# A change to a kernel

A Trainium2 kernel in raw Bass. Each change is traced through the code before it is run; then its result is given, and at the end why.

## The inputs

From the reference program:

~~~python
kernel_name = 'mk_conv_preact_d1_conv_nchw128_r4_928f8c'
_drawn_inputs = setup_inputs
def setup_inputs(seed: int=0):
    np.random.seed(seed)
    _w = jnp.asarray
    def _rec_inputs():
        import jax
        import jax.numpy as jnp
        _gk = jax.random.key(seed)
        x = -7.109e-05 + 0.9999 * jax.random.normal(jax.random.fold_in(_gk, 1), (8, 32, 64, 64), jnp.float32)
        return x
    x = _rec_inputs()
    def _L0_conv_setup():
        import jax, jax.numpy as jnp
        import numpy as np
        B, C, H, W = (8, 32, 64, 64)
        KERNELS = [1, 3, 5]
        def _dwconv(x, w, k):
            return jax.lax.conv_general_dilated(x, w, window_strides=(1, 1), padding=[(k // 2, k // 2), (k // 2, k // 2)], dimension_numbers=('NCHW', 'OIHW', 'NCHW'), feature_group_count=x.shape[1])
        key = jax.random.key(seed)
        ks = jax.random.split(key, 5)
        x = jax.random.normal(ks[0], (B, C, H, W), jnp.float32)
        w1 = jax.random.normal(ks[1], (4 * C, 1, 1, 1), jnp.float32) * 0.2
        w3 = jax.random.normal(ks[2], (4 * C, 1, 3, 3), jnp.float32) * 0.1
        w5 = jax.random.normal(ks[3], (4 * C, 1, 5, 5), jnp.float32) * 0.05
        w_proj = jax.random.normal(ks[4], (4 * C, 12 * C, 1, 1), jnp.float32) * 0.02
        return {'x': x, 'w1': w1, 'w3': w3, 'w5': w5, 'w_proj': w_proj}
    _L0_conv_all = _L0_conv_setup()
    _L0_conv_in = {k: v for k, v in _L0_conv_all.items() if k in ('w1', 'w3', 'w5', 'w_proj')}
    del _L0_conv_all
    return {'x': x, 'L0_conv_w1': _L0_conv_in['w1'], 'L0_conv_w3': _L0_conv_in['w3'], 'L0_conv_w5': _L0_conv_in['w5'], 'L0_conv_w_proj': _L0_conv_in['w_proj']}
def setup_inputs(seed=0):
    import zlib
    import numpy as np
    out = dict(_drawn_inputs(seed))
    spreads = {}
    factors = {}
    for name, (base, spread) in spreads.items():
        noise = np.random.default_rng([zlib.crc32(name.encode()), seed]).standard_normal(out[name].shape)
        drawn = base * np.exp(spread * noise) if base else spread * noise
        out[name] = jnp.asarray(drawn.astype(out[name].dtype))
    for name, factor in factors.items():
        out[name] = (out[name] * factor).astype(out[name].dtype)
    return out
~~~

## The kernel

This version passes the check below.

~~~python
from contextlib import ExitStack
import concourse.bass as bass
from concourse import mybir
ALU = mybir.AluOpType
ACT = mybir.ActivationFunctionType
F32 = mybir.dt.float32
F32R = mybir.dt.float32r
B, C, H, W = 8, 32, 64, 64
PH, PW = H // 2, W // 2
P = 4 * C
HALF = P // 2
PAIRS = B // 2
EPS = 1e-5
BANK_ROWS = 512 // PW
BANKS = PH // BANK_ROWS
PITCH = PW + 2
G_ROWS = PH + 4
G_SIZE = G_ROWS * PITCH + 4
S_SIZE = PH * PITCH + 4
INNER = [(0, -1), (0, 1)] + [(dy, dx) for dy in (-1, 1) for dx in (-1, 0, 1)] + [(0, 0)]
RING = [(dy, dx) for dy in range(-2, 3) for dx in range(-2, 3) if max(abs(dy), abs(dx)) == 2]
POOL_TAPS = [(0, 2), (-2, -2), (-2, 2), (2, -2), (2, 2), (-2, -1), (2, 1), (-1, -2)]
POOL_N = [6, 6, 6, 6, 7, 7, 7, 8]
POOL_OF = [POOL_TAPS[:n] for n in POOL_N]
DVE_FIRST = (0, -2)
DVE_OF = [[DVE_FIRST] + [t for t in RING if t not in POOL_OF[b] + [DVE_FIRST]]
          for b in range(B)]
N_INNER = len(INNER)
N_PROD = [len(taps) - 1 for taps in POOL_OF]
PROD_SIZE = max((PH - abs(dy)) * (PW - abs(dx)) for taps in POOL_OF for dy, dx in taps[1:])
LATE = tuple(range(8))
N_PADS = 7
PRODS = 10
TOP = BANK_ROWS + 1
WARM = (7, 2, 2, 9)
CHUNK = 3
CHUNKS = N_INNER // CHUNK
ACT_SCALED = 6
PARTS = 4
STATS = 12
COLS = 2 + PAIRS - 1
SUMS = 3
SLOTS = 4
HELD = 3
AREAS = 3
ADD_X_AT = {(b + AREAS, 0): b for b in range(B - AREAS)}
ADD_X_AT[(7, 4)] = 5
RING_AFTER_HIGH = {2: 0, 3: 1, 4: 2, 5: 3, 6: 4, 7: 6}
COMBINE_AT = {(0, 8): (1, 1, 2), (1, 0): (2, 2, PAIRS)}
RING_AFTER_WLO = {6: 5}
NEXT_IMAGE_AT = 3
INV_STD_AT = {(0, 2): (3, 2, 3), (1, 2): (4, 3, COLS)}
def products_before(b):
    return sum(N_PROD[:b])
def steps_before(b):
    return sum(len(DVE_OF[n]) - 1 for n in range(b))
def w5_col(tap):
    return (tap[0] + 2) * 5 + tap[1] + 2
W3_AT, W1_AT = 25, 34
N_COEF = 35
def w3_col(tap):
    return W3_AT + (tap[0] + 1) * 3 + tap[1] + 1
def span(d, lo, hi):
    return max(lo, -d), min(hi, PH - d)
def build(nc, x, w1, w3, w5, wp, out):
    with ExitStack() as ctx:
        def sb(name, shape, dt):
            return ctx.enter_context(nc.sbuf_tensor(name, shape, dt))
        def ps(name, shape):
            return ctx.enter_context(nc.psum_tensor(name, shape, F32))
        def sem(name):
            return ctx.enter_context(nc.semaphore(name))
        X = sb("X", [P, PAIRS, PH, W], F32)
        Y = sb("Y", [P, 2, PH, PW, 2], F32)
        G = sb("G", [P, SLOTS, G_SIZE], F32)
        HI = sb("HI", [P, SLOTS, S_SIZE], F32R)
        LO = sb("LO", [P, SLOTS, S_SIZE], F32R)
        RING_SUM = sb("RING_SUM", [P, SUMS, PH, PW], F32)
        PROD = sb("PROD", [P, PRODS, PROD_SIZE], F32)
        F = sb("F", [P, 2, PH * PW], F32)
        wp_sb = sb("wp_sb", [P, 3 * P], F32)
        w_sb = sb("w_sb", [P, N_COEF], F32)
        coef = sb("coef", [P, N_COEF], F32)
        wpT = sb("wpT", [P, 3, P], F32)
        weff = sb("weff", [P, N_INNER, P], F32)
        whi = sb("whi", [P, N_INNER, P], F32R)
        wlo = sb("wlo", [P, N_INNER, P], F32R)
        ident = sb("ident", [P, P], F32)
        ident_ph = sb("ident_ph", [P, P], F32)
        same = sb("same", [P, P], F32)
        mask = sb("mask", [P, PARTS], F32)
        XS = sb("XS", [P, 2, PH * PW], F32)
        stp = sb("stp", [P, 2, STATS], F32)
        spread = sb("spread", [P, 2, PARTS, STATS], F32)
        wp_ph = sb("wp_ph", [P, 3, P], F32)
        avg = sb("avg", [P, P], F32)
        mean = sb("mean", [P, PAIRS], F32)
        mhalf = sb("mhalf", [P, COLS], F32)
        st = sb("st", [P, PAIRS, 4, 6], F32)
        agg = sb("agg", [P, PAIRS, 2], F32)
        agg1 = sb("agg1", [P, 2, 2], F32)
        dev = sb("dev", [P, PAIRS], F32)
        dev2 = sb("dev2", [P, PAIRS], F32)
        vare = sb("vare", [P, COLS], F32)
        rstd = sb("rstd", [P, COLS], F32)
        nbias = sb("nbias", [P, COLS], F32)
        YP = ps("YP", [P, AREAS, PH * PW])
        ACC = ps("ACC", [P, PH, PW])
        WT_PS, SMALL = YP[:, 2, 0:512], YP[:, 2, 512:1024]
        COEF_PS = SMALL[:, 200:200 + N_COEF]
        SPREAD_PS = [YP[:, 1, 512 * n:512 * n + PARTS * STATS] for n in range(2)]
        COMB = [bank[:, 400:400 + 2 * PAIRS].rearrange("p (t s) -> p t s", s=2) for bank in (SMALL, SMALL, WT_PS, WT_PS)]
        x_loaded = [None] + [sem(f"x_loaded{t}") for t in range(1, PAIRS)]
        image_loaded = [sem(f"image_loaded{b}") for b in range(2)]
        xs_loaded = [sem(f"xs_loaded{n}") for n in range(3)]
        wp_loaded, w_loaded = sem("wp_loaded"), sem("w_loaded")
        coef_ready, coef_copied = sem("coef_ready"), sem("coef_copied")
        stat_const, part_stats, spread_done = sem("stat_const"), sem("part_stats"), sem("spread_done")
        spread_summed, agg1_done = sem("spread_summed"), sem("agg1_done")
        low_zero = sem("low_zero")
        const_step, pads_zero = sem("const_step"), sem("pads_zero")
        permuted, hi_top, hi_bottom = sem("permuted"), sem("hi_top"), sem("hi_bottom")
        wt_ready, wpT_ready = sem("wt_ready"), sem("wpT_ready")
        pool_scaled = sem("pool_scaled")
        w5_scaled, weff_step = sem("w5_scaled"), sem("weff_step")
        whi_ready, wlo_ready = sem("whi_ready"), sem("wlo_ready")
        bn_done, agg_done, comb_done = sem("bn_done"), sem("agg_done"), sem("comb_done")
        stat_step, rstd_done, stats_ready = sem("stat_step"), sem("rstd_done"), sem("stats_ready")
        mean_copied, dev_ready, dev2_ready = sem("mean_copied"), sem("dev_ready"), sem("dev2_ready")
        g_ready, hi_ready = sem("g_ready"), sem("hi_ready")
        neg_ready = sem("neg_ready")
        lo_ready = [sem(f"lo_ready{b}") for b in range(B)]
        first_prod, prod_ready, prod_added = sem("first_prod"), sem("prod_ready"), sem("prod_added")
        acc_step, late_done, f_ready = sem("acc_step"), sem("late_done"), sem("f_ready")
        last_bank = sem("last_bank")
        inner_done, conv_done, y_copied = sem("inner_done"), sem("conv_done"), sem("y_copied")
        half_added, last_added, stored = sem("half_added"), sem("last_added"), sem("stored")
        row_added = [sem(f"row_added{b}") for b in range(B - 2)]
        def image(tile, b, at, rows):
            size = rows * PITCH
            return tile[:, b % SLOTS, at:at + size].rearrange("p (r c) -> p r c", c=PITCH)
        def g_image(b, r0=0, r1=PH):
            return image(G, b, (2 + r0) * PITCH, r1 - r0)[:, :, 2:PITCH]
        def g_tap(b, tap, full=False):
            dy, dx = tap
            v = image(G, b, (2 + dy) * PITCH + 2 + dx, PH)[:, :, 0:PW]
            (r0, r1), (c0, c1) = ((0, PH), (0, PW)) if full else (span(dy, 0, PH), span(dx, 0, PW))
            return v[:, r0:r1, c0:c1]
        def part(tile, tap):
            (r0, r1), (c0, c1) = span(tap[0], 0, PH), span(tap[1], 0, PW)
            return tile[:, r0:r1, c0:c1]
        def prod(b, k):
            (r0, r1), (c0, c1) = span(POOL_OF[b][k + 1][0], 0, PH), span(POOL_OF[b][k + 1][1], 0, PW)
            return PROD[:, (products_before(b) + k) % PRODS, 0:(r1 - r0) * (c1 - c0)].rearrange("p (r c) -> p r c", c=c1 - c0)
        def s_image(tile, b, r0=0, r1=PH):
            return image(tile, b, r0 * PITCH, r1 - r0)[:, :, 2:PITCH]
        def of5(tap):
            return coef[:, w5_col(tap):w5_col(tap) + 1]
        block = ctx.enter_context(nc.Block())
        def col(b):
            return b if b < 2 else b // 2 + 1
        def load_image(eng, b, s):
            for i in range(2):
                p0 = HALF * (b % 2) + C * i
                src = x[b].rearrange("c (h i) w -> i c h w", i=2)[i]
                eng.dma_start(X[p0:p0 + C, b // 2, :, :], src).then_inc(s, 16)
        def load_parts(eng, b, c0, c1, s):
            src = x[b].rearrange("c (k r) w -> (c k) (r w)", k=PARTS)
            eng.dma_start(XS[:, b, c0:c1], src[:, c0:c1]).then_inc(s, 16)
        def store_rows(eng, b, i, r0, r1):
            p0 = HALF * (b % 2) + C * i
            dst = out[b].rearrange("c (h i) w -> i c h w", i=2)[i]
            eng.dma_start(dst[:, r0:r1, :], X[p0:p0 + C, b // 2, r0:r1, :]).then_inc(stored, 16)
        @block.sync
        def _(sp):
            load_parts(sp, 0, 0, 512, xs_loaded[0])
            load_parts(sp, 0, 512, 1024, xs_loaded[1])
            load_image(sp, 0, image_loaded[0])
            load_parts(sp, 1, 0, 1024, xs_loaded[2])
            load_image(sp, 1, image_loaded[1])
            for b in range(2, B):
                load_image(sp, b, x_loaded[b // 2])
            def store(b, r0, r1):
                for i in range(2):
                    store_rows(sp, b, i, r0, r1)
            for b in range(B - 2):
                sp.wait_ge(row_added[b], 16)
                store(b, 0, PH)
            for half in range(2):
                sp.wait_ge(half_added, half + 1)
                store(B - 2, half * BANK_ROWS, (half + 1) * BANK_ROWS)
            for half in range(2):
                sp.wait_ge(last_added, 2 * half + 2)
                store_rows(sp, B - 1, 0, half * BANK_ROWS, (half + 1) * BANK_ROWS)
            sp.wait_ge(stored, 16 * (2 * B + 4))
        @block.gpsimd
        def _(pool):
            pool.memset(ident[:, :], 0.0).then_inc(const_step, 1)
            pool.memset(avg[:, :], 0.0).then_inc(const_step, 1)
            pool.wait_ge(const_step, 2)
            pool.affine_select(out=ident[:, :], in_=ident[:, :], compare_op=ALU.not_equal, fill=1.0,
                               base=0, pattern=[[-1, P]], channel_multiplier=1).then_inc(const_step, 1)
            pool.affine_select(out=avg[:, :], in_=avg[:, :], compare_op=ALU.not_equal, fill=0.5,
                               base=0, pattern=[[-1, P]], channel_multiplier=1).then_inc(const_step, 1)
            pool.memset(same[:, :], 0.0).then_inc(stat_const, 1)
            for k in range(PARTS):
                pool.wait_ge(stat_const, k + 1)
                v = same[:, :].rearrange("p (n c) -> p n c", c=C)
                pool.affine_select(out=v, in_=v, compare_op=ALU.not_equal, fill=1.0, base=-k,
                                   pattern=[[0, P // C], [-PARTS, C]], channel_multiplier=1).then_inc(stat_const, 1)
            a = avg[:, :].rearrange("p (b i c) -> p b i c", b=2, i=2)
            for i in range(2):
                pool.wait_ge(const_step, 4 + i)
                pool.affine_select(out=a[:, :, i, :], in_=a[:, :, i, :], compare_op=ALU.not_equal, fill=0.5,
                                   base=-C * (1 - i), pattern=[[-HALF, 2], [-1, C]],
                                   channel_multiplier=1).then_inc(const_step, 1)
            pool.memset(mhalf[:, :], -0.5).then_inc(const_step, 1)
            def inv_std(n, a, b):
                pool.wait_ge(const_step, 7)
                pool.wait_ge(stat_step, n)
                pool.tensor_tensor(rstd[:, a:b], vare[:, a:b], mhalf[:, a:b], ALU.pow).then_inc(rstd_done, 1)
            def low_image(b):
                pool.wait_ge(hi_ready, b + 1)
                if b == 0:
                    pool.wait_ge(hi_top, 2)
                    pool.wait_ge(hi_bottom, 1)
                    pool.wait_ge(g_ready, 2)
                    pool.wait_ge(pads_zero, N_PADS)
                    pool.tensor_tensor(s_image(LO, b), g_image(b), s_image(HI, b).bitcast(F32),
                                       ALU.subtract).then_inc(lo_ready[0], 1)
                else:
                    pool.wait_ge(pads_zero, N_PADS)
                    pool.wait_ge(neg_ready, b)
                    at, size = 2 * PITCH + 2, PH * PITCH - 2
                    pool.dma_start(LO[:, b % SLOTS, 2:2 + size], G[:, b % SLOTS, at:at + size],
                                   accum_op=ALU.add).then_inc(lo_ready[b], 16)
            def sum_products(b):
                pool.wait_ge(first_prod, b + 1)
                for k in range(N_PROD[b]):
                    if k == NEXT_IMAGE_AT and b + 1 < B:
                        low_image(b + 1)
                    pool.wait_ge(prod_ready, products_before(b) + k + 1)
                    if k > 0:
                        pool.wait_ge(prod_added, products_before(b) + k)
                    dst = part(RING_SUM[:, b % SUMS, :, :], POOL_OF[b][k + 1])
                    pool.tensor_tensor(dst, dst, prod(b, k), ALU.add).then_inc(prod_added, 1)
                    if (b, k) in ADD_X_AT:
                        add_x(ADD_X_AT[b, k])
                    if (b, k) in INV_STD_AT:
                        inv_std(*INV_STD_AT[b, k])
            def add_x(b):
                p0, t = HALF * (b % 2), b // 2
                pool.wait_ge(y_copied, 2 * (b + 1))
                pool.dma_start(X[p0:p0 + HALF, t, :, :].rearrange("p h w -> p (h w)"),
                               Y[p0:p0 + HALF, t % 2, :, :, :].rearrange("p h w j -> p (h w j)"),
                               accum_op=ALU.add).then_inc(row_added[b], 16)
            inv_std(1, 0, 1)
            pool.wait_ge(wpT_ready, 1)
            pool.wait_ge(coef_copied, 1)
            for n in range(ACT_SCALED, N_INNER):
                pool.tensor_scalar(weff[:, n, :], wpT[:, 2, :], of5(INNER[n]), None, ALU.mult).then_inc(pool_scaled, 1)
            pool.wait_ge(whi_ready, CHUNKS)
            for k in range(CHUNKS):
                taps = slice(k * CHUNK, (k + 1) * CHUNK)
                pool.tensor_tensor(wlo[:, taps, :], weff[:, taps, :],
                                   whi[:, taps, :].bitcast(F32), ALU.subtract).then_inc(wlo_ready, 1)
                if k == 0:
                    pool.wait_ge(part_stats, 5)
                    pool.tensor_tensor(spread[:, 1, :, :], stp[:, 1, None, :].to_broadcast([P, PARTS, STATS]),
                                       mask[:, :, None].to_broadcast([P, PARTS, STATS]), ALU.mult).then_inc(spread_done, 1)
            low_image(0)
            inv_std(2, 1, 2)
            for b in range(B):
                sum_products(b)
            pool.wait_ge(y_copied, 2 * (B - 1))
            for half in range(2):
                rows = slice(half * BANK_ROWS, (half + 1) * BANK_ROWS)
                xr = X[0:HALF, PAIRS - 1, rows, :].rearrange("p h w -> p (h w)")
                yr = Y[0:HALF, (PAIRS - 1) % 2, rows, :, :].rearrange("p h w j -> p (h w j)")
                pool.tensor_tensor(xr, xr, yr, ALU.add).then_inc(half_added, 1)
        @block.scalar
        def _(act):
            act.dma_start(wp_sb[:, :], wp.rearrange("o c a b -> o (c a b)")).then_inc(wp_loaded, 16)
            act.dma_start(w_sb[:, 0:W3_AT], w5.rearrange("c a h w -> c (a h w)")).then_inc(w_loaded, 16)
            act.dma_start(w_sb[:, W3_AT:W1_AT], w3.rearrange("c a h w -> c (a h w)")).then_inc(w_loaded, 16)
            act.dma_start(w_sb[:, W1_AT:N_COEF], w1.rearrange("c a h w -> c (a h w)")).then_inc(w_loaded, 16)
            def copy_wpT(k):
                act.activation(wpT[:, k, :].rearrange("p (j i o) -> p j i o", j=2, i=2),
                               WT_PS[:, k * P:(k + 1) * P].rearrange("p (i j o) -> p j i o", j=2, i=2),
                               ACT.Copy).then_inc(wpT_ready, 1)
            act.wait_ge(wt_ready, 1)
            copy_wpT(2)
            act.wait_ge(coef_ready, 1)
            act.activation(coef[:, :], COEF_PS, ACT.Copy).then_inc(coef_copied, 1)
            copy_wpT(1)
            act.wait_ge(wpT_ready, 1)
            act.wait_ge(coef_copied, 1)
            def scale_w5(n0, n1):
                for n in range(n0, n1):
                    act.activation(weff[:, n, :], wpT[:, 2, :], ACT.Copy,
                                   scale=of5(INNER[n])).then_inc(w5_scaled, 1)
            scale_w5(0, CHUNK)
            def high_half(r0, r1, j, done):
                src = X[0:HALF, 0, r0:r1, :].rearrange("p h (w j) -> p h w j", j=2)[:, :, :, j]
                act.activation(s_image(HI, 0, r0, r1)[HALF * j:HALF * (j + 1)], src, ACT.Identity,
                               bias=nbias[0:HALF, 0:1], scale=rstd[0:HALF, 0:1]).then_inc(done, 1)
            def normalise(b, r0, r1, done):
                if b >= SLOTS:
                    act.wait_ge(f_ready, b - SLOTS + 1)
                    act.wait_ge(lo_ready[b - SLOTS], 16 if b > SLOTS else 1)
                t, p0 = b // 2, HALF * (b % 2)
                rows = X[p0:p0 + HALF, t, r0:r1, :].rearrange("p h (w j) -> p h w j", j=2)
                for j in range(2):
                    act.activation(g_image(b, r0, r1)[HALF * j:HALF * (j + 1)], rows[:, :, :, j], ACT.Identity,
                                   bias=nbias[p0:p0 + HALF, col(b):col(b) + 1],
                                   scale=rstd[p0:p0 + HALF, col(b):col(b) + 1]).then_inc(done, 1)
            def split(b):
                act.wait_ge(g_ready, 2 * b + 2)
                if b >= SLOTS:
                    act.wait_ge(inner_done, b - SLOTS + 1)
                act.activation(s_image(HI, b), g_image(b), ACT.Copy).then_inc(hi_ready, 1)
                act.wait_ge(hi_ready, b + 1)
                act.activation(s_image(LO, b), s_image(HI, b).bitcast(F32), ACT.Copy,
                               scale=-1.0).then_inc(neg_ready, 1)
            def copy_y(b):
                act.wait_ge(conv_done, b + 1)
                if b >= 4:
                    act.wait_ge(row_added[b - 4], 16)
                p0 = HALF * (b % 2)
                for j in range(2):
                    act.activation(Y[p0:p0 + HALF, b // 2 % 2, :, :, j],
                                   YP[HALF * j:HALF * (j + 1), b % AREAS, :].rearrange("p (h w) -> p h w", w=PW),
                                   ACT.Copy).then_inc(y_copied, 1)
            def products(b):
                if b - SUMS in LATE:
                    act.wait_ge(f_ready, b - SUMS + 1)
                elif b > SUMS:
                    act.wait_ge(acc_step, steps_before(b - SUMS) + 1)
                act.activation(RING_SUM[:, b % SUMS, :, :], g_tap(b, POOL_OF[b][0], True), ACT.Copy,
                               scale=of5(POOL_OF[b][0])).then_inc(first_prod, 1)
                for k in range(N_PROD[b]):
                    if k == NEXT_IMAGE_AT and b + 1 < B:
                        prepare(b + 1)
                    if products_before(b) + k >= PRODS:
                        act.wait_ge(prod_added, products_before(b) + k - PRODS + 1)
                    act.activation(prod(b, k), g_tap(b, POOL_OF[b][k + 1]), ACT.Copy,
                                   scale=of5(POOL_OF[b][k + 1])).then_inc(prod_ready, 1)
            def prepare(b):
                if b in (1, 2, 4):
                    act.wait_ge(stats_ready, {1: 2, 2: 3, 4: COLS}[b])
                if b == 1:
                    act.wait_ge(image_loaded[1], 32)
                normalise(b, 0, PH, g_ready)
                split(b)
            act.wait_ge(pads_zero, N_PADS)
            act.wait_ge(image_loaded[0], 32)
            act.wait_ge(stats_ready, 1)
            high_half(0, TOP, 0, hi_top)
            scale_w5(CHUNK, ACT_SCALED)
            copy_wpT(0)
            high_half(TOP, PH, 0, hi_bottom)
            high_half(TOP, PH, 1, hi_ready)
            normalise(0, 0, PH, g_ready)
            act.wait_ge(g_ready, 2)
            for b in range(B):
                if b >= AREAS:
                    copy_y(b - AREAS)
                products(b)
            copy_y(B - 3)
            copy_y(B - 2)
            for half in range(2):
                act.wait_ge(last_added, 2 * half + 2)
                store_rows(act, B - 1, 1, half * BANK_ROWS, (half + 1) * BANK_ROWS)
        @block.vector
        def _(dve):
            def permute(dst, src):
                dve.tensor_copy(dst.rearrange("p (j i c) -> p j i c", j=2, i=2),
                                src.rearrange("p (i j c) -> p j i c", i=2, j=2)).then_inc(permuted, 1)
            dve.memset(LO[:, SLOTS - 1, :].bitcast(F32), 0.0).then_inc(low_zero, 1)
            for tile, n in ((HI, SLOTS), (LO, SLOTS - 1)):
                v = tile[:, 0:n, 0:PH * PITCH].rearrange("p b (r c) -> p b r c", c=PITCH)
                dve.memset(v[:, :, :, 0:2].bitcast(F32), 0.0).then_inc(pads_zero, 1)
                dve.memset(tile[:, 0:n, PH * PITCH:S_SIZE].bitcast(F32), 0.0).then_inc(pads_zero, 1)
            v = G[:, :, 0:G_ROWS * PITCH].rearrange("p b (r c) -> p b r c", c=PITCH)
            dve.memset(v[:, :, 2:PH + 2, 0:2], 0.0).then_inc(pads_zero, 1)
            dve.memset(G[:, :, 0:2 * PITCH], 0.0).then_inc(pads_zero, 1)
            dve.memset(G[:, :, (PH + 2) * PITCH:G_SIZE], 0.0).then_inc(pads_zero, 1)
            dve.wait_ge(const_step, 3)
            permute(ident_ph[:, :], ident[:, :])
            dve.tensor_reduce(mask[:, :], ident[:, :].rearrange("p (c k) -> p k c", k=PARTS), mybir.AxisListType.X,
                              ALU.add).then_inc(part_stats, 1)
            def bn(t):
                dve.wait_ge(x_loaded[t], 64)
                for q in range(4):
                    rows = X[:, t, q * PH // 4:(q + 1) * PH // 4, :].rearrange("p h w -> p (h w)")
                    dve.bn_stats(st[:, t, q, :], rows).then_inc(bn_done, 1)
            def part_bn(b, n):
                if b == 0 or n == 0:
                    dve.wait_ge(xs_loaded[n + 2 * b], 16)
                dve.bn_stats(stp[:, b, 6 * n:6 * n + 6], XS[:, b, 512 * n:512 * (n + 1)]).then_inc(part_stats, 1)
            def part_variance(b):
                dve.wait_ge(spread_summed, b + 1)
                dve.bn_aggr(agg1[:, b, :], SPREAD_PS[b]).then_inc(agg1_done, 1)
                dve.wait_ge(agg1_done, b + 1)
                dve.tensor_scalar(vare[:, b:b + 1], agg1[:, b, 1:2], EPS, None, ALU.add).then_inc(stat_step, 1)
            def part_bias(b):
                dve.wait_ge(rstd_done, b + 1)
                dve.tensor_scalar(nbias[:, b:b + 1], agg1[:, b, 0:1], rstd[:, b:b + 1], -1.0,
                                  ALU.mult, ALU.mult).then_inc(stats_ready, 1)
            def aggregate(t):
                dve.wait_ge(bn_done, 4 * t)
                dve.bn_aggr(agg[:, t, :], st[:, t, :, :].rearrange("p q s -> p (q s)")).then_inc(agg_done, 1)
            def variance(n, a, b):
                dve.wait_ge(comb_done, n)
                dve.tensor_copy(mean[:, a:b], COMB[a][:, a:b, 0]).then_inc(mean_copied, 1)
                dve.tensor_tensor(dev[:, a:b], agg[:, a:b, 0], COMB[a][:, a:b, 0], ALU.subtract).then_inc(dev_ready, 1)
                dve.wait_ge(dev_ready, n)
                for t in range(a, b):
                    dve.tensor_scalar(dev2[:, t:t + 1], dev[:, t:t + 1], dev[:, t:t + 1], EPS,
                                      ALU.mult, ALU.add).then_inc(dev2_ready, 1)
                dve.wait_ge(dev2_ready, b - 1)
                dve.tensor_tensor(vare[:, a + 1:b + 1], dev2[:, a:b], COMB[a][:, a:b, 1], ALU.add).then_inc(stat_step, 1)
            def bias(n, a, b):
                dve.wait_ge(rstd_done, n + 2)
                dve.wait_ge(mean_copied, n)
                for t in range(a, b):
                    dve.tensor_scalar(nbias[:, t + 1:t + 2], mean[:, t:t + 1], rstd[:, t + 1:t + 2], -1.0,
                                      ALU.mult, ALU.mult).then_inc(stats_ready, 1)
            def add_w3(*taps):
                for n in taps:
                    if n < ACT_SCALED:
                        dve.wait_ge(w5_scaled, n + 1)
                    else:
                        dve.wait_ge(pool_scaled, n - ACT_SCALED + 1)
                    dve.scalar_tensor_tensor(weff[:, n, :], wpT[:, 1, :], coef[:, w3_col(INNER[n]):w3_col(INNER[n]) + 1],
                                             weff[:, n, :], ALU.mult, ALU.add).then_inc(weff_step, 1)
            def cast_w(k):
                taps = slice(k * CHUNK, (k + 1) * CHUNK)
                dve.wait_ge(weff_step, (k + 1) * CHUNK + (k == CHUNKS - 1))
                dve.tensor_copy(whi[:, taps, :], weff[:, taps, :]).then_inc(whi_ready, 1)
            dve.wait_ge(wp_loaded, 16)
            for k in range(3):
                permute(wp_ph[:, k, :], wp_sb[:, k * P:(k + 1) * P])
            part_bn(0, 0)
            part_bn(0, 1)
            dve.wait_ge(part_stats, 3)
            dve.tensor_tensor(spread[:, 0, :, :], stp[:, 0, None, :].to_broadcast([P, PARTS, STATS]),
                              mask[:, :, None].to_broadcast([P, PARTS, STATS]), ALU.mult).then_inc(spread_done, 1)
            part_variance(0)
            dve.wait_ge(wpT_ready, 2)
            dve.wait_ge(coef_copied, 1)
            add_w3(0, 1, 2)
            part_bias(0)
            cast_w(0)
            dve.wait_ge(stats_ready, 1)
            dve.wait_ge(image_loaded[0], 32)
            dve.wait_ge(pads_zero, N_PADS)
            dve.tensor_scalar(s_image(HI, 0, 0, TOP)[HALF:P],
                              X[0:HALF, 0, 0:TOP, :].rearrange("p h (w j) -> p h w j", j=2)[:, :, :, 1],
                              rstd[0:HALF, 0:1], nbias[0:HALF, 0:1], ALU.mult, ALU.add).then_inc(hi_top, 1)
            add_w3(3, 4, 5)
            cast_w(1)
            add_w3(6, 7, 8)
            dve.wait_ge(weff_step, N_INNER)
            dve.wait_ge(wpT_ready, 3)
            dve.scalar_tensor_tensor(weff[:, N_INNER - 1, :], wpT[:, 0, :], coef[:, W1_AT:W1_AT + 1],
                                     weff[:, N_INNER - 1, :], ALU.mult, ALU.add).then_inc(weff_step, 1)
            cast_w(2)
            part_bn(1, 0)
            part_bn(1, 1)
            def add_tap(b, k):
                tap, last = DVE_OF[b][k], len(DVE_OF[b]) - 1
                steps, f_image = steps_before(b), F[:, b % 2, :].rearrange("p (h w) -> p h w", w=PW)
                if k > 0:
                    dve.wait_ge(acc_step, steps + k)
                if k == 0 and b in LATE:
                    if b > 0:
                        dve.wait_ge(f_ready, b)
                    dve.wait_ge(g_ready, 2 * b + 2)
                    dve.tensor_scalar(ACC[:, :, :], g_tap(b, tap, True), of5(tap), None,
                                      ALU.mult).then_inc(acc_step, 1)
                elif k == 0:
                    dve.wait_ge(f_ready, b)
                    dve.wait_ge(prod_added, products_before(b + 1))
                    dve.scalar_tensor_tensor(ACC[:, :, :], g_tap(b, tap, True), of5(tap), RING_SUM[:, b % SUMS, :, :],
                                             ALU.mult, ALU.add).then_inc(acc_step, 1)
                elif k < last:
                    dve.scalar_tensor_tensor(part(ACC, tap), g_tap(b, tap), of5(tap), part(ACC, tap),
                                             ALU.mult, ALU.add).then_inc(acc_step, 1)
                elif b in LATE:
                    dve.scalar_tensor_tensor(part(ACC, tap), g_tap(b, tap), of5(tap), part(ACC, tap),
                                             ALU.mult, ALU.add).then_inc(late_done, 1)
                    dve.wait_ge(late_done, LATE.index(b) + 1)
                    if b >= 2:
                        dve.wait_ge(conv_done, b - 1)
                    dve.wait_ge(prod_added, products_before(b + 1))
                    dve.tensor_tensor(f_image, ACC[:, :, :], RING_SUM[:, b % SUMS, :, :], ALU.add).then_inc(f_ready, 1)
                else:
                    if b >= 2:
                        dve.wait_ge(conv_done, b - 1)
                    dve.scalar_tensor_tensor(f_image, g_tap(b, tap, True), of5(tap), ACC[:, :, :],
                                             ALU.mult, ALU.add).then_inc(f_ready, 1)
            between = {(0, 1): lambda: part_variance(1), (0, 2): lambda: part_bias(1), (0, 3): lambda: (bn(1), aggregate(1)),
                       (0, 4): lambda: (variance(1, 1, 2), bn(2), aggregate(2)), (0, 5): lambda: bias(1, 1, 2),
                       (0, 6): lambda: (bn(3), aggregate(3)), (0, 7): lambda: variance(2, 2, PAIRS),
                       (0, 9): lambda: bias(2, 2, PAIRS)}
            for b in range(B):
                for k in range(len(DVE_OF[b])):
                    add_tap(b, k)
                    if (b, k) in between:
                        between[b, k]()
            for half in range(2):
                dve.wait_ge(last_bank, half + 1)
                r0 = half * BANK_ROWS
                for j in range(2):
                    xr = X[HALF:P, PAIRS - 1, r0:r0 + BANK_ROWS, :].rearrange("p h (w j) -> p h w j", j=2)[:, :, :, j]
                    yr = YP[HALF * j:HALF * (j + 1), (B - 1) % AREAS, r0 * PW:(r0 + BANK_ROWS) * PW].rearrange("p (h w) -> p h w", w=PW)
                    dve.tensor_tensor(xr, yr, xr, ALU.add).then_inc(last_added, 1)
        @block.tensor
        def _(pe):
            def keep_warm(tile, n):
                nc.tensor.matmul(YP[:, 0, 0:n], tile, tile, start=True, stop=True)
            pe.wait_ge(const_step, 3)
            for _ in range(WARM[0]):
                keep_warm(ident[:, :], P)
            for k in range(3):
                pe.wait_ge(permuted, k + 2)
                mm = nc.tensor.transpose(WT_PS[:, k * P:(k + 1) * P], wp_ph[:, k, :], ident[:, :])
            mm.then_inc(wt_ready, 1)
            def sum_parts(b):
                pe.wait_ge(spread_done, b + 1)
                if b == 0:
                    pe.wait_ge(stat_const, PARTS + 1)
                nc.tensor.matmul(SPREAD_PS[b], same[:, :], spread[:, b, :, :].rearrange("p k s -> p (k s)"),
                                 start=True, stop=True).then_inc(spread_summed, 1)
            def combine(n, a, b):
                pe.wait_ge(const_step, 6)
                pe.wait_ge(agg_done, b - 1)
                nc.tensor.matmul(COMB[a][:, a:b, :].rearrange("p t s -> p (t s)"), avg[:, :],
                                 agg[:, a:b, :].rearrange("p t s -> p (t s)"),
                                 start=True, stop=True).then_inc(comb_done, 1)
            def tap_matmuls(b, n, w, tile, start=False, banks=range(BANKS)):
                dy, dx = INNER[n]
                c0, c1 = (0, PW) if abs(dx) < 2 else span(dx, 0, PW)
                for bank in banks:
                    r0, r1 = span(dy, bank * BANK_ROWS, (bank + 1) * BANK_ROWS)
                    src = image(tile, b, (r0 + dy) * PITCH + 2 + dx, r1 - r0)[:, :, c0:c1]
                    dst = YP[:, b % AREAS, r0 * PW:r1 * PW].rearrange("p (r c) -> p r c", c=PW)[:, :, c0:c1]
                    mm = nc.tensor.matmul(dst, w[:, n, :], src, start=start, stop=False, skip_group_check=True)
                return mm
            def high(b):
                if b == 0:
                    pe.wait_ge(hi_top, 2)
                    for bank, k in ((0, 0), (0, 1), (1, 0), (1, 1), (0, 2), (1, 2)):
                        pe.wait_ge(whi_ready, k + 1)
                        if bank == 1 and k == 0:
                            pe.wait_ge(hi_bottom, 1)
                            pe.wait_ge(hi_ready, 1)
                        for n in range(k * CHUNK, (k + 1) * CHUNK):
                            tap_matmuls(b, n, whi, HI, start=(n == 0), banks=[bank])
                else:
                    pe.wait_ge(hi_ready, b + 1)
                    if b == 2:
                        pe.wait_ge(stat_step, 4)
                    if b >= AREAS:
                        pe.wait_ge(y_copied, 2 * (b - AREAS + 1))
                    for n in range(N_INNER):
                        tap_matmuls(b, n, whi, HI, start=(n == 0))
                if b in RING_AFTER_HIGH:
                    ring(RING_AFTER_HIGH[b])
                for n in range(N_INNER):
                    if b == 0 and n % CHUNK == 0:
                        pe.wait_ge(wlo_ready, n // CHUNK + 1)
                        if n == CHUNK:
                            sum_parts(1)
                    tap_matmuls(b, n, wlo, HI)
                if b in RING_AFTER_WLO:
                    ring(RING_AFTER_WLO[b])
            def low(b):
                pe.wait_ge(lo_ready[b], 16 if b > 0 else 1)
                held = HELD if b == B - 1 else 0
                for n in range(N_INNER):
                    mm = tap_matmuls(b, n, whi, LO, banks=range(BANKS) if n < N_INNER - held else [0])
                    if (b, n) in COMBINE_AT:
                        combine(*COMBINE_AT[b, n])
                mm.then_inc(inner_done, 1)
            def ring(b):
                pe.wait_ge(f_ready, b + 1)
                for bank in range(BANKS):
                    if b == B - 1 and bank == 1:
                        for n in range(N_INNER - HELD, N_INNER):
                            tap_matmuls(b, n, whi, LO, banks=[1])
                    cols = slice(bank * 512, (bank + 1) * 512)
                    mm = nc.tensor.matmul(YP[:, b % AREAS, cols], wpT[:, 2, :], F[:, b % 2, cols],
                                          start=False, stop=True, skip_group_check=True)
                    if b == B - 1:
                        mm.then_inc(last_bank, 1)
                if b < B - 1:
                    mm.then_inc(conv_done, 1)
            for _ in range(WARM[1]):
                keep_warm(ident[:, :], P)
            sum_parts(0)
            for _ in range(WARM[2]):
                keep_warm(ident[:, :], P)
            pe.wait_ge(w_loaded, 48)
            nc.tensor.matmul(COEF_PS, ident_ph[:, :], w_sb[:, :], start=True, stop=True).then_inc(coef_ready, 1)
            pe.wait_ge(low_zero, 1)
            zeros = LO[:, SLOTS - 1, :]
            for _ in range(WARM[3]):
                nc.tensor.matmul(YP[:, 0, 0:512], zeros[:, 0:P], zeros[:, 0:512], start=True, stop=True)
            for b in range(B):
                high(b)
                low(b)
            ring(B - 1)
_INS = ["x", "L0_conv_w1", "L0_conv_w3", "L0_conv_w5", "L0_conv_w_proj"]
def kernel(**inputs):
    import numpy as _np
    import concourse.bacc as _bacc
    from concourse import mybir as _mybir
    from concourse.bass_utils import run_bass_kernel_spmd as _run
    nc = _bacc.Bacc("TRN2", target_bir_lowering=False, num_devices=1)
    arrays, args = {}, []
    for name in _INS:
        a = _np.ascontiguousarray(inputs[name])
        arrays[f"in_{name}_dram"] = a
        args.append(nc.dram_tensor(f"in_{name}_dram", a.shape, _mybir.dt.from_np(a.dtype), kind="ExternalInput").ap())
    args.append(nc.dram_tensor("out_dram", (B, C, H, W), F32, kind="ExternalOutput").ap())
    build(nc, *args)
    r = _run(nc, [arrays], core_ids=[0])
    return r.results[0]["out_dram"]
~~~

## The check

Each version is built for the chip and then run in the instruction-level simulator with its race detector on. The run must end, and the outputs must be finite and agree with the reference within bounds. A version can fail by a data race, a semaphore race, a deadlock, NaN or inf, wrong values, a read of memory that it has not written, or a refusal by the build. The simulator fills memory that was never written with NaN and refuses most reads of bytes that still belong to an earlier tile.

## Change 1, to the kernel above

~~~diff
--- before.py
+++ after.py
@@ -32,7 +32,7 @@
 N_PADS = 7
 PRODS = 10
 TOP = BANK_ROWS + 1
-WARM = (7, 2, 2, 9)
+WARM = (7, 4, 1, 10)
 CHUNK = 3
 CHUNKS = N_INNER // CHUNK
 ACT_SCALED = 6
@@ -46,10 +46,10 @@
 ADD_X_AT = {(b + AREAS, 0): b for b in range(B - AREAS)}
 ADD_X_AT[(7, 4)] = 5
 RING_AFTER_HIGH = {2: 0, 3: 1, 4: 2, 5: 3, 6: 4, 7: 6}
-COMBINE_AT = {(0, 8): (1, 1, 2), (1, 0): (2, 2, PAIRS)}
+COMBINE_AT = {(0, 8): (1, 1, 2), (1, 1): (2, 2, PAIRS)}
 RING_AFTER_WLO = {6: 5}
 NEXT_IMAGE_AT = 3
-INV_STD_AT = {(0, 2): (3, 2, 3), (1, 2): (4, 3, COLS)}
+INV_STD_AT = {(0, 3): (3, 2, 3), (1, 2): (4, 3, COLS)}
 def products_before(b):
     return sum(N_PROD[:b])
 def steps_before(b):
@@ -107,6 +107,9 @@
         YP = ps("YP", [P, AREAS, PH * PW])
         ACC = ps("ACC", [P, PH, PW])
         WT_PS, SMALL = YP[:, 2, 0:512], YP[:, 2, 512:1024]
+        W1_PS = ACC[:, 0:P // PW, :].rearrange("p r c -> p (r c)")
+        def wt_ps(k):
+            return WT_PS[:, k * P:(k + 1) * P] if k > 0 else W1_PS
         COEF_PS = SMALL[:, 200:200 + N_COEF]
         SPREAD_PS = [YP[:, 1, 512 * n:512 * n + PARTS * STATS] for n in range(2)]
         COMB = [bank[:, 400:400 + 2 * PAIRS].rearrange("p (t s) -> p t s", s=2) for bank in (SMALL, SMALL, WT_PS, WT_PS)]
@@ -119,6 +122,7 @@
         spread_summed, agg1_done = sem("spread_summed"), sem("agg1_done")
         low_zero = sem("low_zero")
         const_step, pads_zero = sem("const_step"), sem("pads_zero")
+        ident_permuted = sem("ident_permuted")
         permuted, hi_top, hi_bottom = sem("permuted"), sem("hi_top"), sem("hi_bottom")
         wt_ready, wpT_ready = sem("wt_ready"), sem("wpT_ready")
         pool_scaled = sem("pool_scaled")
@@ -254,20 +258,17 @@
                 pool.dma_start(X[p0:p0 + HALF, t, :, :].rearrange("p h w -> p (h w)"),
                                Y[p0:p0 + HALF, t % 2, :, :, :].rearrange("p h w j -> p (h w j)"),
                                accum_op=ALU.add).then_inc(row_added[b], 16)
-            inv_std(1, 0, 1)
             pool.wait_ge(wpT_ready, 1)
             pool.wait_ge(coef_copied, 1)
             for n in range(ACT_SCALED, N_INNER):
+                if n == ACT_SCALED + 1:
+                    inv_std(1, 0, 1)
                 pool.tensor_scalar(weff[:, n, :], wpT[:, 2, :], of5(INNER[n]), None, ALU.mult).then_inc(pool_scaled, 1)
-            pool.wait_ge(whi_ready, CHUNKS)
             for k in range(CHUNKS):
+                pool.wait_ge(whi_ready, min(k + 2, CHUNKS))
                 taps = slice(k * CHUNK, (k + 1) * CHUNK)
                 pool.tensor_tensor(wlo[:, taps, :], weff[:, taps, :],
                                    whi[:, taps, :].bitcast(F32), ALU.subtract).then_inc(wlo_ready, 1)
-                if k == 0:
-                    pool.wait_ge(part_stats, 5)
-                    pool.tensor_tensor(spread[:, 1, :, :], stp[:, 1, None, :].to_broadcast([P, PARTS, STATS]),
-                                       mask[:, :, None].to_broadcast([P, PARTS, STATS]), ALU.mult).then_inc(spread_done, 1)
             low_image(0)
             inv_std(2, 1, 2)
             for b in range(B):
@@ -286,20 +287,25 @@
             act.dma_start(w_sb[:, W1_AT:N_COEF], w1.rearrange("c a h w -> c (a h w)")).then_inc(w_loaded, 16)
             def copy_wpT(k):
                 act.activation(wpT[:, k, :].rearrange("p (j i o) -> p j i o", j=2, i=2),
-                               WT_PS[:, k * P:(k + 1) * P].rearrange("p (i j o) -> p j i o", j=2, i=2),
+                               wt_ps(k).rearrange("p (i j o) -> p j i o", j=2, i=2),
                                ACT.Copy).then_inc(wpT_ready, 1)
-            act.wait_ge(wt_ready, 1)
+            act.wait_ge(wp_loaded, 16)
+            for k in (2, 1, 0):
+                act.activation(wp_ph[:, k, :].rearrange("p (j i c) -> p j i c", j=2, i=2),
+                               wp_sb[:, k * P:(k + 1) * P].rearrange("p (i j c) -> p j i c", i=2, j=2),
+                               ACT.Copy).then_inc(permuted, 1)
+            act.wait_ge(wt_ready, 2)
             copy_wpT(2)
+            copy_wpT(1)
             act.wait_ge(coef_ready, 1)
             act.activation(coef[:, :], COEF_PS, ACT.Copy).then_inc(coef_copied, 1)
-            copy_wpT(1)
             act.wait_ge(wpT_ready, 1)
             act.wait_ge(coef_copied, 1)
             def scale_w5(n0, n1):
                 for n in range(n0, n1):
                     act.activation(weff[:, n, :], wpT[:, 2, :], ACT.Copy,
                                    scale=of5(INNER[n])).then_inc(w5_scaled, 1)
-            scale_w5(0, CHUNK)
+            scale_w5(0, ACT_SCALED)
             def high_half(r0, r1, j, done):
                 src = X[0:HALF, 0, r0:r1, :].rearrange("p h (w j) -> p h w j", j=2)[:, :, :, j]
                 act.activation(s_image(HI, 0, r0, r1)[HALF * j:HALF * (j + 1)], src, ACT.Identity,
@@ -356,10 +362,10 @@
             act.wait_ge(image_loaded[0], 32)
             act.wait_ge(stats_ready, 1)
             high_half(0, TOP, 0, hi_top)
-            scale_w5(CHUNK, ACT_SCALED)
-            copy_wpT(0)
             high_half(TOP, PH, 0, hi_bottom)
             high_half(TOP, PH, 1, hi_ready)
+            act.wait_ge(wt_ready, 3)
+            copy_wpT(0)
             normalise(0, 0, PH, g_ready)
             act.wait_ge(g_ready, 2)
             for b in range(B):
@@ -373,9 +379,6 @@
                 store_rows(act, B - 1, 1, half * BANK_ROWS, (half + 1) * BANK_ROWS)
         @block.vector
         def _(dve):
-            def permute(dst, src):
-                dve.tensor_copy(dst.rearrange("p (j i c) -> p j i c", j=2, i=2),
-                                src.rearrange("p (i j c) -> p j i c", i=2, j=2)).then_inc(permuted, 1)
             dve.memset(LO[:, SLOTS - 1, :].bitcast(F32), 0.0).then_inc(low_zero, 1)
             for tile, n in ((HI, SLOTS), (LO, SLOTS - 1)):
                 v = tile[:, 0:n, 0:PH * PITCH].rearrange("p b (r c) -> p b r c", c=PITCH)
@@ -386,7 +389,8 @@
             dve.memset(G[:, :, 0:2 * PITCH], 0.0).then_inc(pads_zero, 1)
             dve.memset(G[:, :, (PH + 2) * PITCH:G_SIZE], 0.0).then_inc(pads_zero, 1)
             dve.wait_ge(const_step, 3)
-            permute(ident_ph[:, :], ident[:, :])
+            dve.tensor_copy(ident_ph[:, :].rearrange("p (j i c) -> p j i c", j=2, i=2),
+                            ident[:, :].rearrange("p (i j c) -> p j i c", i=2, j=2)).then_inc(ident_permuted, 1)
             dve.tensor_reduce(mask[:, :], ident[:, :].rearrange("p (c k) -> p k c", k=PARTS), mybir.AxisListType.X,
                               ALU.add).then_inc(part_stats, 1)
             def bn(t):
@@ -438,18 +442,18 @@
                 taps = slice(k * CHUNK, (k + 1) * CHUNK)
                 dve.wait_ge(weff_step, (k + 1) * CHUNK + (k == CHUNKS - 1))
                 dve.tensor_copy(whi[:, taps, :], weff[:, taps, :]).then_inc(whi_ready, 1)
-            dve.wait_ge(wp_loaded, 16)
-            for k in range(3):
-                permute(wp_ph[:, k, :], wp_sb[:, k * P:(k + 1) * P])
+            def spread_parts(b):
+                dve.wait_ge(part_stats, 3 + 2 * b)
+                dve.tensor_tensor(spread[:, b, :, :], stp[:, b, None, :].to_broadcast([P, PARTS, STATS]),
+                                  mask[:, :, None].to_broadcast([P, PARTS, STATS]), ALU.mult).then_inc(spread_done, 1)
             part_bn(0, 0)
             part_bn(0, 1)
-            dve.wait_ge(part_stats, 3)
-            dve.tensor_tensor(spread[:, 0, :, :], stp[:, 0, None, :].to_broadcast([P, PARTS, STATS]),
-                              mask[:, :, None].to_broadcast([P, PARTS, STATS]), ALU.mult).then_inc(spread_done, 1)
-            part_variance(0)
+            spread_parts(0)
             dve.wait_ge(wpT_ready, 2)
             dve.wait_ge(coef_copied, 1)
-            add_w3(0, 1, 2)
+            add_w3(0)
+            part_variance(0)
+            add_w3(1, 2)
             part_bias(0)
             cast_w(0)
             dve.wait_ge(stats_ready, 1)
@@ -468,6 +472,7 @@
             cast_w(2)
             part_bn(1, 0)
             part_bn(1, 1)
+            spread_parts(1)
             def add_tap(b, k):
                 tap, last = DVE_OF[b][k], len(DVE_OF[b]) - 1
                 steps, f_image = steps_before(b), F[:, b % 2, :].rearrange("p (h w) -> p h w", w=PW)
@@ -500,10 +505,10 @@
                         dve.wait_ge(conv_done, b - 1)
                     dve.scalar_tensor_tensor(f_image, g_tap(b, tap, True), of5(tap), ACC[:, :, :],
                                              ALU.mult, ALU.add).then_inc(f_ready, 1)
-            between = {(0, 1): lambda: part_variance(1), (0, 2): lambda: part_bias(1), (0, 3): lambda: (bn(1), aggregate(1)),
-                       (0, 4): lambda: (variance(1, 1, 2), bn(2), aggregate(2)), (0, 5): lambda: bias(1, 1, 2),
-                       (0, 6): lambda: (bn(3), aggregate(3)), (0, 7): lambda: variance(2, 2, PAIRS),
-                       (0, 9): lambda: bias(2, 2, PAIRS)}
+            between = {(0, 0): lambda: part_variance(1), (0, 2): lambda: part_bias(1), (0, 3): lambda: (bn(1), aggregate(1)),
+                       (0, 5): lambda: (variance(1, 1, 2), bn(2), aggregate(2)), (0, 6): lambda: bias(1, 1, 2),
+                       (0, 8): lambda: (bn(3), aggregate(3)), (1, 0): lambda: variance(2, 2, PAIRS),
+                       (1, 2): lambda: bias(2, 2, PAIRS)}
             for b in range(B):
                 for k in range(len(DVE_OF[b])):
                     add_tap(b, k)
@@ -523,10 +528,12 @@
             pe.wait_ge(const_step, 3)
             for _ in range(WARM[0]):
                 keep_warm(ident[:, :], P)
-            for k in range(3):
-                pe.wait_ge(permuted, k + 2)
-                mm = nc.tensor.transpose(WT_PS[:, k * P:(k + 1) * P], wp_ph[:, k, :], ident[:, :])
-            mm.then_inc(wt_ready, 1)
+            for n, k in enumerate((2, 1, 0)):
+                pe.wait_ge(permuted, n + 1)
+                nc.tensor.transpose(wt_ps(k), wp_ph[:, k, :], ident[:, :]).then_inc(wt_ready, 1)
+            pe.wait_ge(ident_permuted, 1)
+            pe.wait_ge(w_loaded, 48)
+            nc.tensor.matmul(COEF_PS, ident_ph[:, :], w_sb[:, :], start=True, stop=True).then_inc(coef_ready, 1)
             def sum_parts(b):
                 pe.wait_ge(spread_done, b + 1)
                 if b == 0:
@@ -570,9 +577,9 @@
                     ring(RING_AFTER_HIGH[b])
                 for n in range(N_INNER):
                     if b == 0 and n % CHUNK == 0:
+                        if n == 0:
+                            sum_parts(1)
                         pe.wait_ge(wlo_ready, n // CHUNK + 1)
-                        if n == CHUNK:
-                            sum_parts(1)
                     tap_matmuls(b, n, wlo, HI)
                 if b in RING_AFTER_WLO:
                     ring(RING_AFTER_WLO[b])
@@ -602,8 +609,6 @@
             sum_parts(0)
             for _ in range(WARM[2]):
                 keep_warm(ident[:, :], P)
-            pe.wait_ge(w_loaded, 48)
-            nc.tensor.matmul(COEF_PS, ident_ph[:, :], w_sb[:, :], start=True, stop=True).then_inc(coef_ready, 1)
             pe.wait_ge(low_zero, 1)
             zeros = LO[:, SLOTS - 1, :]
             for _ in range(WARM[3]):
~~~

### Trace

1. The diff, in order.
 - WARM becomes (7, 4, 1, 10): counts of dummy matmuls into YP area 0.
 - `COMBINE_AT` moves combine 2 from (1,0) to (1,1). `INV_STD_AT` moves inv_std 3 from (0,2) to (0,3).
 - `W1_PS` and `wt_ps` put transpose k=0 in ACC bank 0.
 - New semaphore `ident_permuted`.
 - Pool: `inv_std(1,0,1)` moves inside the scaling loop. The wlo loop waits on `whi_ready` per chunk. The spread-1 block is removed.
 - ACT: writes `wp_ph`, copies wpT in order 2, 1, coef, and does all six `scale_w5` early. `copy_wpT(0)` moves after `high_half`, behind `wt_ready` 3.
 - DVE: permutes removed, `spread_parts` added, `part_variance(0)` after `add_w3(0)`, `between` shifted.
 - PE: transposes in order 2, 1, 0, COEF matmul early, `sum_parts(1)` at n==0.

2. Who writes `wp_ph` before PE reads it? ACT waits `wp_loaded` 16, then writes k=2,1,0 with `permuted` 1,2,3. PE waits `permuted, n + 1` for the same order (2,1,0). The DVE's wp_loaded wait went with its reads of wp_sb. `ident_ph` is written by DVE after const_step 3, and PE waits `ident_permuted` 1 before COEF. Its other input has w_loaded 48. Both are covered.

3. Could the transposes collide with ACT reads in PSUM? k=2 and k=1 share WT_PS, bank YP[:,2,0:512]. ACT waits `wt_ready` 2, so both have landed before either copy. The third transpose goes to ACC rows 0..3, 128 floats in a different bank. COEF goes to SMALL, again another bank, and ACT reads it after `coef_ready`. The Trainium skill makes a collision a matter of the same bank and quadrant; no pair here shares one unordered.

4. Is ACC free around the third transpose? ACT reads it after `wt_ready` 3 and raises `wpT_ready` to 3. The first DVE write of ACC is `add_tap(0,0)`. Before it, the DVE passes `dve.wait_ge(wpT_ready, 3)` ahead of the w1 addition. The ACC reuse is closed by that line.

5. wpT counts: copy 2 gives 1, copy 1 gives 2, copy 0 gives 3. Pool waits 1 and reads wpT[2]; DVE waits 2 and reads wpT[1]; the w1 addition waits 3 and reads wpT[0]. All agree with the indices.

6. Does the start-up make a cycle? Pool scales n=6, then `inv_std(1,0,1)` waits stat_step 1. That comes from `part_variance(0)`, after `add_w3(0)`, which needs w5_scaled 1, wpT_ready 2 and coef_copied, all from ACT without stats. `part_variance(0)` needs spread_summed 1, from PE after the transposes, COEF and warm-up, with spread_done 1 raised earlier on DVE. Next `add_w3(1,2)` needs w5_scaled 3, and `part_bias(0)` needs rstd_done 1 from Pool. stats_ready 1 releases ACT `high_half`, then `copy_wpT(0)`, which waits only on PE. DVE `add_w3(6,7,8)` needs pool_scaled 3, issued after inv_std. No loop closes.

7. wlo: `min(k + 2, CHUNKS)` gives 2, 3, 3 for k=0,1,2. Chunk k needs k+1, so each is met. While Pool reads weff 0..2, DVE may be writing weff 6..8, which are disjoint. Chunk 2 waits for 3, after the w1 addition since `cast_w(2)` waits weff_step 10.

8. Spread 1: DVE part_bn(1,0) waits xs_loaded[2]; part_stats runs 1 (mask), 3, 5, and `spread_parts(1)` waits 5. spread_done rises to 2, now from one engine only. PE `sum_parts(1)` follows the whi matmuls, which need whi_ready 3, raised before spread_parts(1) on DVE. DVE reaches `add_tap(0,0)` on g_ready 2 from ACT, then `part_variance(1)` on spread_summed 2. PE does not depend on anything past that point here. Before high(1) overwrites area 1, hi_ready 2 requires stats_ready 2, hence the bn_aggr reads are over.

9. Image 0, moved statistics. DVE_OF[0] has 1+9 = 10 taps, k=0..9, so key (0,8) exists.
 - (0,2) part_bias(1) waits rstd_done 2, Pool's `inv_std(2,1,2)` before the sums, on stat_step 2. Met.
 - (0,3) raises agg_done 1. PE low(0), n=8, runs combine 1, since lo_ready[0] precedes on Pool.
 - (0,5) variance(1) waits comb_done 1 and gives stat_step 3.
 - (0,6) bias(1) waits rstd_done 3, from Pool after its k=3. That k=3 first runs low_image(1), needing hi_ready 2 and neg_ready 1 from ACT prepare(1), which wants stats_ready 2 only. Then prod_ready 4. Met.
 - (0,8) raises agg_done to 3. (0,9) waits prod_added 5, reached after Pool k=4.

10. Does the shift into image 1 deadlock? DVE (1,0) needs f_ready 1 and g_ready 4, both done, then variance(2) waits comb_done 2. PE low(1), n=1, needs lo_ready[1] 16 (Pool k=3 of image 0) and agg_done 3; neither needs image 1's DVE taps. stat_step 4 then serves Pool `inv_std(4,...)` after (1,2), whose product needs ACT k=0..2, before prepare(2). ACT prepare(2) needs stats_ready 3, already raised. DVE bias(2) at (1,2) waits rstd_done 4 and takes stats_ready to 5 = COLS for prepare(4). The chain ends.

11. COMB[2] is in WT_PS, area 2 bank 0. Its earlier readers, the wpT copies, precede whi_ready. high(2) overwrites area 2 after `pe.wait_ge(stat_step, 4)`, which follows variance(2)'s last COMB read. That closes the later combine.

12. Remaining legality: the ACT permutes have three free dims [2,2,32], an SBUF copy ScalarE can do. `W1_PS` merges contiguous rows and stays within one 2 KiB bank. The extra warm matmuls touch YP area 0 only, before high(0) starts it with n=0.

13. No unordered access, unmet wait or altered value was found. The riskiest new access is the w1 transpose in ACC against the ring accumulator, closed by `dve.wait_ge(wpT_ready, 3)`. The next riskiest is the variance moved to (1,0), closed by step 10's chain. The forecast is a pass.

Verdict before the run: it passes the check (chance of passing: 92 in 100).

### Result

The version passed the check. It also gave the right result on a Trainium2 chip.

## Why change 1 passed

A near version failed with a data race:

~~~text
PsumBankConflict: PSUM bank conflict (core 0): Activation READ(YP) and the earlier PE WRITE(YP) both use PSUM bank 4, partitions 0-31, and nothing orders them: the earlier instruction is PE instruction #10 and engine Activation is only synchronized with PE instructions through #8.
Prior Instruction I-878 :  PE Matmult wait:S[permuted]>=3 out=[dt.float32@YP_set+2048:[[3072, 128], [1, 128]]] in=[dt.float32@ident_set:[[128, 128], [1, 128]], dt.float32@wp_ph_set:[[384, 128], [1, 128]]] start_tensor_calc=True stop_tensor_calc=True is_transpose=True tile_size=(128, 128) tile_position=(0, 0)  update:S[wt_ready]++1
[cut]
~~~

From that version to this one:

~~~diff
--- before.py
+++ after.py
@@ -108,4 +108,7 @@
         ACC = ps("ACC", [P, PH, PW])
         WT_PS, SMALL = YP[:, 2, 0:512], YP[:, 2, 512:1024]
+        W1_PS = ACC[:, 0:P // PW, :].rearrange("p r c -> p (r c)")
+        def wt_ps(k):
+            return WT_PS[:, k * P:(k + 1) * P] if k > 0 else W1_PS
         COEF_PS = SMALL[:, 200:200 + N_COEF]
         SPREAD_PS = [YP[:, 1, 512 * n:512 * n + PARTS * STATS] for n in range(2)]
@@ -285,5 +288,5 @@
             def copy_wpT(k):
                 act.activation(wpT[:, k, :].rearrange("p (j i o) -> p j i o", j=2, i=2),
-                               WT_PS[:, k * P:(k + 1) * P].rearrange("p (i j o) -> p j i o", j=2, i=2),
+                               wt_ps(k).rearrange("p (i j o) -> p j i o", j=2, i=2),
                                ACT.Copy).then_inc(wpT_ready, 1)
             act.wait_ge(wp_loaded, 16)
@@ -292,7 +295,6 @@
                                wp_sb[:, k * P:(k + 1) * P].rearrange("p (i j c) -> p j i c", i=2, j=2),
                                ACT.Copy).then_inc(permuted, 1)
-            act.wait_ge(wt_ready, 1)
+            act.wait_ge(wt_ready, 2)
             copy_wpT(2)
-            act.wait_ge(wt_ready, 2)
             copy_wpT(1)
             act.wait_ge(coef_ready, 1)
@@ -529,5 +531,5 @@
             for n, k in enumerate((2, 1, 0)):
                 pe.wait_ge(permuted, n + 1)
-                nc.tensor.transpose(WT_PS[:, k * P:(k + 1) * P], wp_ph[:, k, :], ident[:, :]).then_inc(wt_ready, 1)
+                nc.tensor.transpose(wt_ps(k), wp_ph[:, k, :], ident[:, :]).then_inc(wt_ready, 1)
             pe.wait_ge(ident_permuted, 1)
             pe.wait_ge(w_loaded, 48)
~~~

The change raises `wt_ready` once per transpose, so ACT can copy transposes 2 and 1 while PE is still on the last one. That is where it could most easily break: a copy out of YP bank 4 while PE writes the same bank. Two lines keep it right. `act.wait_ge(wt_ready, 2)` stands before `copy_wpT(2)`, so both transposes into WT_PS have landed before either is read. `wt_ps(k)` sends transpose 0 to `W1_PS` in ACC, another bank, and `act.wait_ge(wt_ready, 3)` precedes its copy.

The near version put all three transposes in `WT_PS`, bank 4, and waited 1, then 2. Its message names an Activation READ of YP and PE instruction #10, which waits `permuted` >= 3, the third transpose, while ACT is synchronized only through #8. With seven warm matmuls first, the transposes are #8, #9 and #10 if counted from 1, so the reader is likely `copy_wpT(2)`, after `wt_ready` 1. Disjoint columns do not help: the PSUM page of the Trainium skill sets the rule by bank and quadrant, reads included. In the kernel before the change one `wt_ready` increment, on the last transpose, ordered all three before any copy.

ACC's reuse is ordered by `dve.wait_ge(wpT_ready, 3)` before the first `add_tap`.

The trace in hindsight. The forecast was right. Step 3 decided it, with step 4 for ACC's reuse. Two slips: step 8 says "part_stats runs 1 (mask), 3, 5"; `part_bn` raises it by 1 each, so it runs 1, 2, 3, 4, 5, though 3 and 5 are the values waited for. Step 9 says that `prepare(1)` wants `stats_ready` 2 only; it also waits `image_loaded[1]` 32, which comes from loads that SP issues without any wait, so no cycle follows. Step 10's counts recount correctly: `stats_ready` goes 1, 2, 3, then 4 and 5 with `COLS` 5. The pass settles the doubts of steps 6 and 10 about a cycle in the simulator, and the chip run gave the right result too. No step rests on left-out lines.

To carry over. When a change splits one completion increment over several TensorE writes into per-write increments, check for each reader which later writes still go to its PSUM bank and quadrant, even at disjoint columns, and whether its wait count covers them.
